# A change to a kernel

A Trainium2 kernel in raw Bass. Each change is traced through the code before it is run; then its result is given, and at the end why.

## The inputs

From the reference program:

~~~python
kernel_name = 'mk_adaln_d1_jaxref_r8_f7d8bc'
~~~

The reference program's inputs, by name, type and shape:

~~~text
L0_attn_x: float32 [16, 512, 128]
L0_attn_Win: float32 [128, 256]
L0_attn_bin_: float32 [256]
L0_attn_Bp: float32 [256, 16]
L0_attn_Cp: float32 [16, 256]
L0_attn_Dp: float32 [256]
L0_attn_Wout: float32 [256, 128]
L0_attn_bout: float32 [128]
L0_ffn_Wr: float32 [128, 8]
L0_ffn_br: float32 [8]
L0_ffn_W1: float32 [8, 128, 512]
L0_ffn_b1: float32 [8, 512]
L0_ffn_g1: float32 [8, 512]
L0_ffn_be1: float32 [8, 512]
L0_ffn_W2: float32 [8, 512, 128]
L0_ffn_b2: float32 [8, 128]
L0_ffn_g2: float32 [8, 128]
L0_ffn_be2: float32 [8, 128]
L0_c: float32 [16, 128]
L0_wmod: float32 [128, 768]
~~~

## The kernel

This version passes the check below. Parts that the changes do not touch are left out, as marked.

~~~python
from contextlib import ExitStack
import concourse.bass as bass
from concourse import mybir
def adaln_ssm_moe_kernel(nc, x_in, win_in, bin_in, bp_in, cp_in, dp_in, wout_in, bout_in, wr_in, br_in,
                         w1_in, b1_in, g1_in, be1_in, w2_in, b2_in, g2_in, be2_in, c_in, wmod_in, out):
    F32, F32R, BF16 = mybir.dt.float32, mybir.dt.float32r, mybir.dt.bfloat16
    I32, U32 = mybir.dt.int32, mybir.dt.uint32
    ALU = mybir.AluOpType
    ACT = mybir.ActivationFunctionType
    AX = mybir.AxisListType.X
    B, L, D = x_in.shape
    P = 128
    J = L // P
    T = B * L
    NT = T // P
    DI, NS = bp_in.shape
    CI = DI // P
    E, _, F = w1_in.shape
    CF = F // P
    TOPK = 2
    EPS = 1e-5
    DECAY = 0.9
    REGION = T + P
    EXPERT_TILES = TOPK * NT + E - 1
    SPARE = E * REGION
    NSPARE = EXPERT_TILES - TOPK * NT
    ROW = D + 2
# ... lines 28 to 30 left out
    ROUND1 = (ROUND1_BATCHES * J * TOPK * P - E * (P - 1)) // P
    ROUND2 = EXPERT_TILES - ROUND1
    assert ROUND1 % 8 == 0 and GROUP_ENDS[-1] == B and max(ROUND1, ROUND2) <= P
    assert D == P and B % 8 == 0 and E * CF == 4 * J * TOPK
# ... lines 35 to 37 left out
    results_d = nc.dram_tensor("expert_results", (TOPK * T, D), F32, kind="Internal").ap()
    results_v = results_d.rearrange("(n p k) d -> p n (k d)", p=P, k=TOPK)
    sums_d = nc.dram_tensor("column_sums", (2, E, D), F32, kind="Internal").ap()
    shifts_d = nc.dram_tensor("expert_shifts", (E, 3 * D), F32, kind="Internal").ap()
    gates_d = nc.dram_tensor("gate_b_rows", (1, B * D), F32, kind="Internal").ap()
    with ExitStack() as ctx:
        def sb(name, shape, dt=F32):
            return ctx.enter_context(nc.sbuf_tensor(name, shape, dt))
        def sem(name):
            return ctx.enter_context(nc.semaphore(name))
# ... lines 48 to 52 left out
        SLOTS = 8
        shifts = sb("shifts", [P, SLOTS, 3 * D])
        shifts_flat = shifts[:].rearrange("p n d -> p (n d)")
# ... lines 56 to 66 left out
        bp = sb("bp", [P, CI, NS])
        cp = sb("cp", [NS, DI])
        cpT = sb("cpT", [P, CI, NS])
        ccol = sb("ccol", [P, CI])
# ... lines 71 to 77 stand in the diff
        cT = sb("cT", [P, B])
        mod = sb("mod", [P, 5, B])
        mod_sign = sb("mod_sign", [P, B])
        mod_abs = sb("mod_abs", [P, B])
# ... lines 82 to 96 left out
        offs = sb("offs", [P, P], I32)
        ident = sb("ident", [P, P])
        before = sb("before", [P, P], BF16)
        ones = sb("ones", [P, P], BF16)
        decay = sb("decay", [P, L])
        eps = sb("eps", [P, 1])
        root_of_eps = sb("root_of_eps", [P, 1])
        iota_e = sb("iota_e", [P, E])
        iota_ei = sb("iota_ei", [P, E], I32)
        base_e = sb("base_e", [P, E])
        token_i = sb("token_i", [P, NT], I32)
        token = sb("token", [P, NT])
        padding = sb("padding", [P, ROW])
        lead = sb("lead", [P, NT])
        n1 = [sb(f"n1_{q}", [P, J, D]) for q in range(2)]
        h1T = [sb(f"h1T_{q}", [P, L]) for q in range(2)]
        xi = [sb(f"xi_{q}", [P, CI, L]) for q in range(2)]
        scan = [sb(f"scan_{q}", [P, L]) for q in range(2)]
        spare_gb = [sb("spare_gb_0", [P, L]), sb("spare_gb_1", [P, L], F32R)]
        b1f = spare_gb[0][0:E, :]
        b1lo = spare_gb[1][0:E, :]
        assert L == F
        mixT_both = sb("mixT_both", [P, 2, L])
        mixT = [mixT_both[:, q, :] for q in range(2)]
# ... lines 121 to 129 left out
        RING = 4
        rows_ring = sb("rows_ring", [P, RING, J, ROW])
        rows = [rows_ring[:, k, :, :] for k in range(RING)]
# ... lines 133 to 135 left out
        hot = [sb(f"hot_{q}", [P, J, TOPK, E]) for q in range(2)]
        hots = [sb(f"hots_{q}", [P, J + 1, E], BF16) for q in range(2)]
        region = sb("region", [P, E], BF16)
        placed = [sb(f"placed_{q}", [P, J, TOPK, E]) for q in range(2)]
        slot = [sb(f"slot_{k}", [P, J, TOPK], I32) for k in range(RING)]
# ... lines 141 to 143 left out
        cnt_i = sb("cnt_i", [P, GROUPS, E], I32)
        nt_i = sb("nt_i", [P, EE], I32)
# ... lines 146 to 162 left out
        tile_e = sb("tile_e", [P, EXPERT_TILES])
        experts = sb("experts", [P, EXPERT_TILES], I32)
        tile_row = sb("tile_row", [P, EXPERT_TILES], I32)
        hrow = [sb(f"hrow_{n}", [P, ROW])[:] for n in range(SLOTS)]
# ... lines 167 to 171 left out
        mve = [sb(f"mve_{q}", [P, 2, 2]) for q in range(2)]
        sde = [sb(f"sde_{q}", [P, 2]) for q in range(2)]
        rse = [sb(f"rse_{q}", [P, 2]) for q in range(2)]
        v0 = [wmod[:, n * D:(n + 1) * D] for n in range(2)]
        v = [sb(f"v_{q}", [P, D]) for q in range(2)]
        sty = [sb(f"sty_{q}", [P, 6]) for q in range(2)]
        vg = [sb(f"vg_{q}", [P, D]) for q in range(2)]
# ... lines 179 to 197 stand in the diff
        idle_rows = rows_ring[:].rearrange("p k j r -> p (k j r)")
        late01 = {11: early01[1],
                  12: idle_rows[:, 0:J * TOPK * D].rearrange("p (j k) -> p j k", j=J),
                  13: idle_rows[:, J * TOPK * D:2 * J * TOPK * D].rearrange("p (j k) -> p j k", j=J),
                  14: mixT_both[:].rearrange("p q l -> p (q l)").rearrange("p (j k) -> p j k", j=J),
                  15: W2[:].rearrange("p e d -> p (e d)")[:, 0:J * TOPK * D].rearrange("p (j k) -> p j k", j=J)}
        late_gb = {11: second_gb[0], 12: second_gb[1], 13: early_gb[1], 14: second_gb[0], 15: early_gb[0]}
        late_total = {b: bank[b % 4][:].rearrange("p (j d) -> p j d", j=J) for b in range(EARLY, LAST)}
        assert EARLY == 11 and LAST == 15 and GROUP_ENDS[-2] == LAST
        XL = B // 2
        x_loaded = [sem(f"x_loaded{n}") for n in range(XL)]
        small_loaded = sem("small_loaded")
        c_loaded, mod_loaded, first_x_loaded = sem("c_loaded"), sem("mod_loaded"), sem("first_x_loaded")
        b1_zeroed, b2_zeroed = sem("b1_zeroed"), sem("b2_zeroed")
# ... lines 212 to 218 stand in the diff
        pool_consts = sem("pool_consts")
        dve_setup, act_setup, pe_setup = sem("dve_setup"), sem("act_setup"), sem("pe_setup")
        gb_stored, gb_loaded, b1_stored = sem("gb_stored"), sem("gb_loaded"), sem("b1_stored")
        (n1_ready, t1_done, h1T_ready, xi0_done, xi1_done, xi0_ready, xi1_ready, z_done,
         scan_ready, mix_ready, mix_done) = [sem(n) for n in (
             "n1_ready", "t1_done", "h1T_ready", "xi0_done", "xi1_done", "xi0_ready", "xi1_ready", "z_done",
             "scan_ready", "mix_ready", "mix_done")]
        (x1_ready, n2_ready, t2_done, h2T_ready, back_done, logit_done, rows_ready, logit_ready, best_ready,
         besti_ready, hot_ready, hots_ready, carry_ready, rank_done, placed_ready, slot_ready,
         ids_ready) = [sem(n) for n in (
# ... lines 229 to 231 left out
        mv_ready, ve_ready, guess_ready, nm_ready = [sem(n) for n in ("mv_ready", "ve_ready", "guess_ready", "nm_ready")]
        newton = [[sem(f"{what}{n}_ready") for what in ("sq", "hv", "rs")] for n in range(2)]
        cube_ready = sem("cube_ready")
        stats_ready, first_stats_ready = sem("stats_ready"), sem("first_stats_ready")
        rows_stored = [sem(f"rows_stored{k}") for k in range(RING)]
        sums_done, sums_copied, sums_stored, sums_loaded, w2_ready = (
            sem("sums_done"), sem("sums_copied"), sem("sums_stored"), sem("sums_loaded"), sem("w2_ready"))
        count_done, counts_ready, table_step, spread_ready, spread_done, table_ready, padding_stored = (
            sem("count_done"), sem("counts_ready"), sem("table_step"), sem("spread_ready"), sem("spread_done"),
            sem("table_ready"), sem("padding_stored"))
        hrow_loaded = [sem(f"hrow_loaded{n}") for n in range(SLOTS)]
        (t3_done, h3hi_ready, h3lo_ready, h_done, r_ready, tr_done, rT_ready, y_done, stf_ready, v0_ready, v_ready, sty_ready,
         vg_ready, vs_ready, y_ready, target_ready) = [sem(n) for n in (
# ... lines 245 to 251 stand in the diff
            sem("late_gb_ready"), sem("late_total_done"), sem("late_out_ready"), sem("last_sum_ready"), sem("last_gb_ready"), sem("last_out_ready"))
        out_stored = sem("out_stored")
        lead_ready, half_gate_ready, gates_ready, last_y_ready = sem("lead_ready"), sem("half_gate_ready"), sem("gates_ready"), sem("last_y_ready")
        early_loaded = [sem(f"early_loaded{q}") for q in range(2)]
        early_y0g_ready, early_sum_ready, early_gb_ready, early_out_ready = (
            sem("early_y0g_ready"), sem("early_sum_ready"), sem("early_gb_ready"), sem("early_out_ready"))
        block = ctx.enter_context(nc.Block())
        PER = 16 * J * TOPK
        def on(i, n):
            return not isinstance(i, int) or 0 <= i < n
        FIRST1, LAST1 = -2, B + 2
        TURN = 8
        FIRST2, LAST2 = -1, EXPERT_TILES + 4
        assert B % RING == 0 and E == B // 2
        def stored(b, k):
            return (b - k) * (PER // RING)
        def norms(s):
            return slice(0 if on(s - 1, EXPERT_TILES) else 1, 2 if on(s - 4, EXPERT_TILES) else 1)
        def run(step, first):
            for s in range(first, LAST1 + 1):
                step(s, s % 2, s // 2, s % RING)
# ... lines 273 to 281 stand in the diff
            return bass.ds(b * J, J)
        @block.sync
        def _(sp):
            sp.dma_start(c_sb[:], c_in).then_inc(c_loaded, 16)
# ... lines 286 to 296 left out
            sp.dma_start(br[:], br_in.rearrange("(o e) -> o e", o=1).broadcast_to([P, E])).then_inc(small_loaded, 16)
# ... lines 298 to 319 left out
            sp.dma_start(shifts_d[:, 0:D].rearrange("(o e) d -> o e d", o=1), w2_sums[0:1, :, :]).then_inc(shifts_stored, 16)
            sp.wait_ge(sums_stored, 16)
            sp.wait_ge(shifts_stored, 16)
            sp.dma_start(means[:, 0:E, :], sums_d[1:2].broadcast_to([P, E, D])).then_inc(sums_loaded, 16)
# ... lines 324 to 326 left out
            sp.dma_start(b1_parts[0:1, :, :].bitcast(F32), b1hi[:].bitcast(F32)).then_inc(b1_stored, 16)
            sp.dma_start(b1_parts[1:2, :, :].bitcast(F32), b1lo[:].bitcast(F32)).then_inc(b1_stored, 16)
# ... lines 329 to 334 left out
            for n in range(2):
                sp.dma_start(shifts_d[:, (1 + n) * D:(2 + n) * D], second_gains[n]).then_inc(shifts_stored, 16)
# ... lines 337 to 339 left out
            starts = [sp.value_load(tile_row[0:1, n:n + 1], min_val=0, max_val=SPARE + (NSPARE - 1) * P) for n in range(SLOTS)]
            for k in range(RING):
                sp.wait_ge(rows_stored[k], stored((ROUND1_BATCHES + RING - 1 - k) // RING * RING + k, k))
            def load_rows(i, n, start):
                sp.dma_start(hrow[n], rows_d[bass.ds(start, P), :]).then_inc(hrow_loaded[n], 16)
# ... lines 345 to 353 stand in the diff
                sp.wait_ge(target_ready, i + 1 - SLOTS)
                load_rows(i, i % SLOTS, start)
                load_shifts(i - SHIFT_LAG)
            for n in range(SLOTS):
                load_rows(n, n, starts[n])
            for n in range(SLOTS - SHIFT_LAG):
# ... lines 360 to 362 left out
            sp.dma_start(gb_rows[:], gates_d.rearrange("o (b d) -> o b d", b=B).broadcast_to([P, B, D])).then_inc(gb_loaded, 16)
            sp.wait_ge(counts_ready, 1)
            for e in range(E):
                n = sp.value_load(cnt_i[0:1, GROUPS - 1, e:e + 1], min_val=0, max_val=T)
                sp.dma_start(rows_d[bass.ds(n + e * REGION, P), :], padding[:]).then_inc(padding_stored, 16)
            for i in range(SLOTS, ROUND1):
                load_next(i)
            sp.wait_ge(table_ready, 2)
            sp.wait_ge(spare_stored, 16 * NSPARE)
            sp.wait_ge(padding_stored, 16 * E)
            for k in range(RING):
# ... lines 374 to 380 stand in the diff
                if b >= 2:
                    sp.wait_ge(early_sum_ready, (b - 1) * J)
                sp.dma_start(early01[b % 2], results_v[:, tiles(b), :]).then_inc(early_loaded[b % 2], 16)
# ... lines 384 to 398 stand in the diff
            sp.wait_ge(early_sum_ready, (EARLY - 1) * J)
            load_late(11)
            for n in range(EXPERT_TILES - SHIFT_LAG, EXPERT_TILES):
                load_shifts(n)
            store_early(EARLY - 2)
# ... lines 404 to 410 left out
            store_early(EARLY - 1)
            def store_late(b):
                sp.wait_ge(late_out_ready, b - EARLY + 1)
# ... lines 414 to 418 left out
            for b in range(EARLY, LAST - 1):
# ... lines 420 to 425 left out
        def _(pool):
            nc.gpsimd.iota(offs[:], pattern=[[1, P]], base=0, channel_multiplier=-1).then_inc(pool_consts, 1)
            nc.gpsimd.iota(iota_ei[:], pattern=[[1, E]], base=0, channel_multiplier=0).then_inc(pool_consts, 1)
            nc.gpsimd.iota(token_i[:], pattern=[[TOPK * P, NT]], base=0, channel_multiplier=TOPK).then_inc(pool_consts, 1)
# ... lines 430 to 446 left out
            def rows_of(b):
                pool.wait_ge(rows_ready, b + 1)
                pool.wait_ge(ids_ready, b + 1)
                pool.wait_ge(slot_ready, b + 1)
                pool.nop(nofuse=True)
            def store_rows(q, n):
                nc.gpsimd.indirect_dma_start(
                    out=rows_d, out_offset=bass.IndirectOffsetOnAxis(ap=slot[q][:, n // TOPK, n % TOPK:n % TOPK + 1], axis=0),
                    in_=rows[q][:, n // TOPK, :], in_offset=None).then_inc(rows_stored[q], 16)
            def store_batch(b, q):
# ... lines 457 to 476 stand in the diff
                else:
# ... lines 478 to 486 stand in the diff
                    pool.wait_ge(gb_loaded, 16)
                if b >= 2:
                    pool.wait_ge(early_out_ready, (b - 2) * J + j + 1)
                nc.gpsimd.tensor_tensor(early_gb[b % 2][:, j:j + 1, :], ysum[b % 2][:, j:j + 1, :], gb_rows[:, b:b + 1, :],
                                        ALU.mult).then_inc(early_gb_ready, 1)
            def early_out_of(b, j):
# ... lines 493 to 526 stand in the diff
        def _(act):
            act.wait_ge(c_loaded, 16)
            nc.scalar.activation(c_act[:], c_sb[:], ACT.Silu).then_inc(act_setup, 1)
            act.wait_ge(dve_setup, SETUP_PADDING)
            for e in range(E):
                ins = nc.scalar.activation(b1_parts[:, e, :], padding[:, 0:1].broadcast_to([P, F]), ACT.Copy)
            ins.then_inc(b1_zeroed, 1)
            def split_b1():
                act.wait_ge(gains_loaded, 48)
                act.wait_ge(dve_setup, SETUP_PADDING)
                nc.scalar.activation(b1hi[:], b1f[:], ACT.Copy).then_inc(act_setup, 1)
                nc.scalar.activation(onesr[:], onesf[:], ACT.Copy).then_inc(act_setup, 1)
            def normalise(b, dst, x_tiles, rs_, nm_, pieces):
                for j in pieces:
                    ins = nc.scalar.activation(dst[:, j:j + 1, :], X[:, bass.ds(b * J + j, 1), :], ACT.Identity,
                                               bias=nm_[:, x_tiles + j:x_tiles + j + 1],
                                               scale=rs_[:, x_tiles + j:x_tiles + j + 1])
                return ins
            def mixer_step(s, q, e, k):
                if on(s - 1, B):
                    act.wait_ge(scan_ready, s)
                    nc.scalar.activation(mixT[1 - q][:], scan[1 - q][:], ACT.Identity, bias=ga_bout[:, bass.ds(s - 1, 1)],
                                         scale=mod[:, 2, bass.ds(s - 1, 1)]).then_inc(mix_ready, 1)
                if on(s, B):
                    act.wait_ge(xi0_done, s + 1)
                    nc.scalar.activation(xi[q][:, 0, :], bank[1][:], ACT.Silu, bias=bcol[:, 0:1]).then_inc(xi0_ready, 1)
                    act.wait_ge(xi1_done, s + 1)
                    nc.scalar.activation(xi[q][:, 1, :], bank[2][:], ACT.Silu, bias=bcol[:, 1:2]).then_inc(xi1_ready, 1)
                if on(s - 2, B):
                    act.wait_ge(t2_done, s - 1)
                    nc.scalar.activation(h2T[q][:], bank[6][:], ACT.Identity, bias=mod[:, 3, bass.ds(s - 2, 1)],
                                         scale=mod[:, 4, bass.ds(s - 2, 1)]).then_inc(h2T_ready, 1)
# ... lines 559 to 561 left out
                if isinstance(s, int) and s == -1:
# ... lines 563 to 566 left out
                if on(s + 1, B):
                    act.wait_ge(t1_done, s + 2)
                    nc.scalar.activation(h1T[1 - q][:], bank[0][:], ACT.Identity, bias=mod[:, 0, bass.ds(s + 1, 1)],
                                         scale=mod[:, 1, bass.ds(s + 1, 1)]).then_inc(h1T_ready, 1)
                if on(s - 1, B):
                    normalise(s - 1, n2[1 - q], 0, rs[q], nm[q], range(J // 2, J)).then_inc(n2_ready, 1)
                if on(s - 2, B):
                    act.wait_ge(back_done, s - 1)
                    k2 = (k - 2) % RING
                    if on(s - 2 - RING, B):
                        act.wait_ge(rows_stored[k2], stored(s - 2, k2))
                    nc.scalar.activation(rows[k2][:, :, 0:D], bank[6][:].rearrange("p (j d) -> p j d", j=J),
                                         ACT.Copy).then_inc(rows_ready, 1)
# ... lines 580 to 588 stand in the diff
                if j == 0:
                    act.wait_ge(early_loaded[b % 2], b // 2 * 16 + 16)
                    if b >= 2:
                        act.wait_ge(early_sum_ready, (b - 1) * J)
                nc.scalar.activation(y0g[b % 2][:, j, :], early01[b % 2][:, j, 0:D], ACT.Copy,
                                     scale=gate[:, 0, b * J + j:b * J + j + 1]).then_inc(early_y0g_ready, 1)
            def late_y0g(b, groups):
# ... lines 596 to 598 left out
                for j in groups:
                    nc.scalar.activation(y0g[b % 2][:, j, :], late01[b][:, j, 0:D], ACT.Copy,
                                         scale=gate[:, 0, b * J + j:b * J + j + 1]).then_inc(early_y0g_ready, 1)
            def expert_step(s, n):
                q = n % 2
# ... lines 604 to 609 stand in the diff
                if on(s - 3, EXPERT_TILES):
                    act.wait_ge(v0_ready, s - 2)
                    if on(s - 5, EXPERT_TILES):
                        act.wait_ge(vg_ready, s - 4)
                    nc.scalar.activation(v[1 - q][:], v0[1 - q], ACT.Relu).then_inc(v_ready, 1)
                if on(s - 1, EXPERT_TILES):
                    act.wait_ge(tr_done, s)
                    nc.scalar.activation(rT[1 - q][:], bank[3 * q][:], ACT.Copy).then_inc(rT_ready, 1)
                if on(s - 6, LAST_SHIFTED):
                    act.wait_ge(vg_ready, s - 5)
# ... lines 620 to 633 stand in the diff
                    late_y0g(EARLY, range(HALF, J))
            run_tiles(expert_step)
            def write_late(b):
                act.wait_ge(late_total_done, b - EARLY + 1)
                nc.scalar.activation(X[:, tiles(b), :], late_total[b], ACT.Copy).then_inc(late_out_ready, 1)
            for b in range(EARLY + 1, LAST):
                late_y0g(b, range(J))
                if b > EARLY + 1:
# ... lines 642 to 648 left out
        def _(dve):
# ... lines 650 to 667 left out
            vec.memset(eps[:], EPS)
# ... lines 669 to 671 left out
            assert done[0] == SETUP_PADDING
            dve.wait_ge(pe_setup, 1)
            mark(vec.tensor_copy(cT[:], bank[0][:, 0:B]))
            assert done[0] == SETUP_CT
            def first_mods():
# ... lines 677 to 679 left out
                vec.tensor_scalar(mod[:, 1, :], m[:, 1, :], 1.0, None, ALU.add)
                vec.tensor_copy(mod[:, 3, :], m[:, 3, :])
                mark(vec.tensor_scalar(mod[:, 4, :], m[:, 4, :], 1.0, None, ALU.add))
                assert done[0] == SETUP_MOD
# ... lines 684 to 686 left out
                vec.tensor_scalar(mod_sign[:], mod_sign[:], -1.0, None, ALU.add)
                mark(vec.tensor_scalar(gb_sign[:], gb_sign[:], -1.0, None, ALU.add))
# ... lines 689 to 694 left out
                assert done[0] == SETUP_GB
            def gains_setup():
# ... lines 697 to 700 left out
                assert done[0] == SETUP_SUMS
                dve.wait_ge(act_setup, 2)
                mark(vec.tensor_tensor(b1lo[:], b1f[:], b1hi[:], ALU.subtract))
                assert done[0] == SETUP_END
# ... lines 705 to 709 left out
            def spread_table(parts):
                ends_, past_, hop_, jump_ = [t[:, 0:parts] for t in (ends, past, hop, jump)]
                link(vec.tensor_tensor_scan(ends_, ones_e[:, 0:parts], nt_f[:, 0:parts], 0.0, ALU.mult, ALU.add))
                vec.tensor_scalar(past_, ends_, own_tile[:], None, ALU.is_le)
                link(vec.scalar_tensor_tensor(hop_, ends_, own_tile[:], jump_, ALU.is_le, ALU.mult))
                vec.tensor_reduce(own_e[:], past_, axis=AX, op=ALU.add)
                link(vec.tensor_reduce(own_hop[:], hop_, axis=AX, op=ALU.add))
                link(vec.scalar_tensor_tensor(own_row[:], own_tile[:], float(P), own_hop[:], ALU.mult, ALU.add))
                if parts > E:
                    vec.tensor_reduce(own_turn[:], past[:, E - 1:parts - E:E], axis=AX, op=ALU.add)
# ... lines 720 to 752 left out
            def mixer_step(s, q, e, k):
# ... lines 754 to 756 left out
                k3 = (k - 3) % RING
                any_norm = on(a, B) or on(b, B)
                if on(a, B):
                    dve.wait_ge(z_done, s)
                    vec.tensor_tensor_scan(scan[p][:], decay[:], bank[3][:], 0.0, ALU.mult, ALU.add).then_inc(scan_ready, 1)
# ... lines 762 to 774 left out
                if on(c, B):
                    dve.wait_ge(logit_done, c + 1)
                    vec.tensor_tensor(logit[p][:], bank[7][:, 0:J * E].rearrange("p (j e) -> p j e", j=J),
                                      br[:].rearrange("p (o e) -> p o e", o=1).broadcast_to([P, J, E]),
                                      ALU.add).then_inc(logit_ready, 1)
# ... lines 780 to 798 left out
                if on(c, B):
# ... lines 800 to 804 left out
                    if on(c - RING, B):
                        dve.wait_ge(rows_stored[k3], stored(c, k3))
                    vec.tensor_copy(rows[k3][:, :, D], token[:, tiles(c)])
                    dve.wait_ge(hot_ready, c + 1)
                    vec.tensor_tensor(hots[p][:, 0:J, :], hot[p][:, :, 0, :], hot[p][:, :, 1, :], ALU.add).then_inc(hots_ready, 1)
                    vec.tensor_copy(rows[k3][:, :, D + 1], besti[p][:, :, 0]).then_inc(ids_ready, 1)
                if on(a, B):
                    xa = X[:, tiles(a), :]
                    dve.wait_ge(mix_done, s)
                    vec.tensor_tensor(xa, xa, bank[5][:].rearrange("p (j d) -> p j d", j=J), ALU.add).then_inc(x1_ready, 1)
# ... lines 815 to 834 left out
                def refine(n):
                    if any_norm:
# ... lines 837 to 840 left out
                        vec.scalar_tensor_tensor(rs[q][:, both], hv[q][:, both] if n else sq[q][:, both], 1.5 * 0.375 if n else 5.0,
                                                 rs[q][:, both], ALU.add, ALU.mult).then_inc(newton[n][2], 1)
# ... lines 843 to 848 left out
                if any_norm:
                    dve.wait_ge(mv_ready, s + 3)
                    vec.tensor_scalar(ve[q][:, both], mv[q][:, both, 1], EPS, None, ALU.add).then_inc(ve_ready, 1)
                if any_norm:
# ... lines 853 to 857 left out
                    vec.tensor_scalar(rs[q][:, both].bitcast(I32), ve[q][:, both].bitcast(I32), -0.5, float(0x5F3759DF),
                                      ALU.mult, ALU.add).then_inc(guess_ready, 1)
                square(0)
                times_v(0)
                if on(c, B):
                    dve.wait_ge(rank_done, c + 1)
                    if isinstance(c, int) and c in GROUP_ENDS[:-1]:
                        vec.tensor_copy(cnt_i[:, GROUP_ENDS.index(c), :], bank[7][:, COUNTS])
                    if isinstance(c, int) and c == ROUND1_BATCHES + 1:
                        write_table(bank[7], 0, ROUND1)
                    vec.tensor_tensor(placed[p][:], hot[p][:],
                                      bank[7][:, J * E:2 * J * E].rearrange("p (j o e) -> p j o e", j=J, o=1)
                                      .broadcast_to([P, J, TOPK, E]), ALU.mult).then_inc(placed_ready, 1)
                cube()
                refine(0)
                if on(c, B):
                    with nc.allow_low_precision(reason="a whole number up to 64"):
                        vec.tensor_reduce(hots[q][:, J, :], hots[p][:].rearrange("p j e -> p e j"), axis=AX,
                                          op=ALU.add).then_inc(carry_ready, 1)
                square(1)
                if on(c, B):
                    dve.wait_ge(placed_ready, c + 1)
                    with nc.allow_low_precision(reason="one whole number below 2**24 and zeros"):
                        vec.tensor_reduce(slot[k3][:], placed[p][:], axis=AX, op=ALU.add).then_inc(slot_ready, 1)
# ... lines 882 to 887 left out
                if on(s - 3, B):
                    if isinstance(s, int) and s == 3:
                        dve.wait_ge(sums_loaded, 16)
                    for m in range(2):
                        n = (s - 3) * 2 + m
                        ins = vec.scalar_tensor_tensor(W2[:, bass.ds(n, 1), :], W2[:, bass.ds(n, 1), :], g1T[:, bass.ds(n, 1)],
                                                       means[:, bass.ds(e - 2 + q, 1), :], ALU.mult, ALU.subtract)
                    ins.then_inc(w2_ready, 1)
                if isinstance(s, int) and c == ROUND1_BATCHES:
                    round1_table()
            mixer_step(FIRST1, 0, FIRST1 // 2, FIRST1 % RING)
# ... lines 899 to 905 left out
            mark(vec.tensor_reduce(ccol[:], cpT[:], axis=AX, op=ALU.add))
            dve.wait_ge(dve_setup, SETUP_GB + 2)
            vec.tensor_scalar(fcol[:], dcol[:], -DECAY, None, ALU.mult)
            mark(vec.tensor_tensor(ecol[:], ccol[:], dcol[:], ALU.add))
# ... lines 910 to 914 left out
            assert done[0] == SETUP_MIX
            mixer_step(FIRST1 + 1, 1, (FIRST1 + 1) // 2, (FIRST1 + 1) % RING)
            gains_setup()
            run(mixer_step, FIRST1 + 2)
# ... lines 919 to 946 stand in the diff
                    if on(s - 7, LAST_SHIFTED):
# ... lines 948 to 958 stand in the diff
                if on(s - 4, EXPERT_TILES):
                    dve.wait_ge(v_ready, s - 3)
                    dve.nop(nofuse=True)
# ... lines 962 to 964 left out
                    dve.nop(nofuse=True)
                    vec.bn_stats(stf[p][:], r[p][:]).then_inc(stf_ready, 1)
                if on(s - 4, EXPERT_TILES):
                    dve.wait_ge(sty_ready, s - 3)
# ... lines 969 to 984 stand in the diff
                    late_sum(EARLY, range(HALF, J))
                if isinstance(s, int) and s == 0:
                    round2_table()
                if isinstance(s, int) and s == 4:
                    all_gates()
                if isinstance(s, int) and s == 2:
                    dve.wait_ge(spread_done, 2)
                    write_table(bank[5], ROUND1, EXPERT_TILES)
                    dve.wait_ge(table_ready, 2)
            def all_gates():
                dve.wait_ge(half_gate_ready, 1)
                vec.tensor_scalar(gate[:, 1, :], gate[:, 0, :], -0.5, 0.5, ALU.mult, ALU.add)
                vec.tensor_scalar(gate[:, 0, :], gate[:, 0, :], 0.5, 0.5, ALU.mult, ALU.add).then_inc(gates_ready, 1)
            def early_sum(b, j):
                dve.wait_ge(early_y0g_ready, b * J + j + 1)
                if b >= 2 and j == 0:
                    dve.wait_ge(early_gb_ready, (b - 1) * J)
                ins = vec.scalar_tensor_tensor(ysum[b % 2][:, j, :], early01[b % 2][:, j, D:2 * D],
                                               gate[:, 1, b * J + j:b * J + j + 1], y0g[b % 2][:, j, :], ALU.mult, ALU.add)
                ins.then_inc(early_sum_ready, 1)
            def late_sum(b, groups):
                for j in groups:
                    dve.wait_ge(early_y0g_ready, b * J + j + 1)
                    if j == 0 and b - 2 < EARLY:
                        dve.wait_ge(early_gb_ready, (b - 1) * J)
                    if j == 0 and b - 2 >= EARLY:
                        dve.wait_ge(late_gb_ready, b - 1 - EARLY)
                    ins = vec.scalar_tensor_tensor(ysum[b % 2][:, j, :], late01[b][:, j, D:2 * D],
                                                   gate[:, 1, b * J + j:b * J + j + 1], y0g[b % 2][:, j, :], ALU.mult, ALU.add)
# ... lines 1014 to 1018 left out
            def late_gb_of(b):
                dve.wait_ge(early_sum_ready, (b + 1) * J)
                if b == EARLY:
                    dve.wait_ge(gb_loaded, 16)
                if b == 13:
                    dve.wait_ge(early_out_ready, (EARLY - 1) * J)
                if b == 14:
                    dve.wait_ge(late_total_done, 1)
                vec.tensor_tensor(late_gb[b], ysum[b % 2][:], gb_rows[:, b:b + 1, :].broadcast_to([P, J, D]),
                                  ALU.mult).then_inc(late_gb_ready, 1)
            late_gb_of(EARLY)
            for b in range(EARLY + 1, LAST):
                late_sum(b, range(J))
                late_gb_of(b)
            dve.wait_ge(early_out_ready, EARLY * J)
            for h in range(2):
# ... lines 1035 to 1038 left out
                vec.tensor_tensor(late_gb[LAST][:, part, :], ysum[LAST % 2][:, part, :],
                                  gb_rows[:, LAST:B, :].broadcast_to([P, HALF, D]), ALU.mult).then_inc(last_gb_ready, 1)
                dve.wait_ge(last_gb_ready, h + 1)
                vec.tensor_tensor(x_part, x_part, late_gb[LAST][:, part, :], ALU.add).then_inc(last_out_ready, 1)
        @block.tensor
        def _(pe):
# ... lines 1045 to 1074 left out
            def mixer_step(s, q, e, k):
# ... lines 1076 to 1110 left out
                if on(s, B):
# ... lines 1112 to 1116 left out
                    mm(bank[3][:, 1:L], wv[:, 1, :], xi[q][:, 1, 0:L - 1], start=False, stop=True).then_inc(z_done, 1)
# ... lines 1118 to 1142 left out
            pe.wait_ge(b1_stored, 32)
# ... lines 1144 to 1150 left out
            def expert_step(s, n):
                q, p = n % 2, 1 - n % 2
                if on(s + 1, EXPERT_TILES):
                    row_slot = (n + 1) % SLOTS
                    pe.wait_ge(hrow_loaded[row_slot], (s + 1 + SLOTS - row_slot) * (16 // SLOTS))
                    tr(bank[6 + p][:, 0:P], hrow[row_slot][:, 0:D], ident[:]).then_inc(t3_done, 1)
                if on(s, EXPERT_TILES):
# ... lines 1158 to 1165 left out
                    mm(h, h3lo[q][:], W1hi[:, bass.ds(e, 1), :], start=False, stop=True).then_inc(h_done, 1)
# ... lines 1167 to 1173 left out
                if on(s - 2, EXPERT_TILES):
# ... lines 1175 to 1177 left out
                    if on(s - 4, EXPERT_TILES):
                        pe.wait_ge(v0_ready, s - 3)
# ... lines 1180 to 1193 left out
            for b in range(EARLY, LAST):
                pe.wait_ge(late_gb_ready, b - EARLY + 1)
# ... lines 1196 to 1215 left out
~~~

## The check

Each version is built for the chip and then run in the instruction-level simulator with its race detector on. The run must end, and the outputs must be finite and agree with the reference within bounds. A version can fail by a data race, a semaphore race, a deadlock, NaN or inf, wrong values, a read of memory that it has not written, or a refusal by the build. The simulator fills memory that was never written with NaN and refuses most reads of bytes that still belong to an earlier tile. The race detector takes semaphore waits and drains, with what follows from them, as order. Queue order serves between TensorE's matmuls and transposes, except in the row-tile case below; on another engine it does not order a compute instruction's write after an earlier compute instruction's read, whatever the distance. It also counts as data races, when nothing orders them, two engines on one PSUM bank and 32-partition quadrant, reads included; two matmuls from different row tiles of one tiling mode into one bank and quadrant; and two Pool instructions in which different Q7 cores both read or both write the same 16 partitions, the cores being counted from each operand's start partition. A wait on an engine's compute instruction covers its earlier compute instructions. Most reads of SBUF or PSUM bytes last written under another tensor's name are refused, padding included.

## Change 1, to the kernel above

~~~diff
--- before.py
+++ after.py
@@ -71,7 +71,7 @@
         ecol = sb("ecol", [P, CI])
         fcol = sb("fcol", [P, CI])
         RESULTS = 8
-        y = [sb(f"y_{q}", [P, D]) for q in range(RESULTS)]
+        y = [sb(f"y_{q}", [P, D])[:] for q in range(RESULTS)]
         setup_rows = [t[0:B, :] for t in y[0:4]]
         c_sb = setup_rows[0]
         c_act = setup_rows[1]
@@ -179,19 +179,40 @@
         VS = 8
         vs = [wmod[:, (2 + n) * D:(3 + n) * D] for n in range(4)] + [sb(f"vs_{n}", [P, D])[:] for n in range(4, VS)]
         second_gains = [t[0:E, :] for t in vs[VS - 2:]]
-        target = [sb(f"target_{n}", [P, 1], I32) for n in range(8)]
+        TARGETS = 32
+        target = [sb(f"target_{n}", [P, 1], I32) for n in range(TARGETS)]
         gate = sb("gate", [P, TOPK, NT])
         COUNTS = slice(2 * J * E, 2 * J * E + E)
         y0g = n1
         ysum = n2
         EARLY_TURN = 6
         EARLY = EXPERT_TILES // 8 + 1 - EARLY_TURN
+        FIRST_COMBINED, LAST_COMBINED = 52, EXPERT_TILES - 3
         LAST = B - 1
         HALF = J // 2
         LAST_SHIFTED = EXPERT_TILES - 5
         def tiles_for(b):
             return GROUP_ENDS[[b < end for end in GROUP_ENDS].index(True)] * J * TOPK + E - 1
-        assert all(tiles_for(b) + 8 <= (EARLY_TURN + b - (b > 0)) * 8 for b in range(EARLY))
+        def piece_tile(b, j):
+            return FIRST_COMBINED + (b * J + j) * (LAST_COMBINED - FIRST_COMBINED) // (EARLY * J - 1)
+        def pieces_at(i):
+            return [(b, j) for b in range(EARLY) for j in range(J) if piece_tile(b, j) == i]
+        assert all(tiles_for(b) + 13 <= piece_tile(b, 0) for b in range(EARLY))
+        WIDE_UNTIL = 32
+        xi_flat = [t[:].rearrange("p c l -> p (c l)") for t in xi]
+        y += [xi_flat[0][:, n * D:(n + 1) * D] for n in range(RESULTS)]
+        mix_flat = mixT_both[:].rearrange("p q l -> p (q l)")
+        shift_rows = [shifts[:, n, :] for n in range(SLOTS)]
+        shift_rows += [of[:, n * 3 * D:(n + 1) * 3 * D] for of in (xi_flat[1], mix_flat) for n in range(2)]
+        shift_rows += [scan[0][:, 0:3 * D], scan[1][:, 0:3 * D], spare_gb[0][:, 0:3 * D], spare_gb[1][:, 0:3 * D].bitcast(F32)]
+        def ring(i):
+            return i % (2 * SLOTS) if i < WIDE_UNTIL else i % SLOTS
+        def pair(i):
+            return ring(i) // 2
+        def pair_uses(i):
+            return sum(pair(m) == pair(i) for m in range(min(i // 2 * 2 + 2, EXPERT_TILES)))
+        def last_user(i):
+            return max((m for m in range(i) if ring(m) == ring(i)), default=None)
         early01 = [t[:].rearrange("p c l -> p (c l)").rearrange("p (j k) -> p j k", j=J) for t in xi]
         early_gb = [t[:, :].rearrange("p (j d) -> p j d", j=J) for t in scan]
         second_gb = [t[:, :].bitcast(F32).rearrange("p (j d) -> p j d", j=J) for t in spare_gb]
@@ -212,7 +233,7 @@
         w1_loaded = [sem(f"w1_loaded{q}") for q in range(2)]
         w2_loaded, gains_loaded, second_gains_loaded, shifts_stored = (
             sem("w2_loaded"), sem("gains_loaded"), sem("second_gains_loaded"), sem("shifts_stored"))
-        shifts_loaded = [sem(f"shifts_loaded{n}") for n in range(SLOTS)]
+        shifts_loaded = [sem(f"pair_of_shifts_loaded{n}") for n in range(SLOTS)]
         b2_loaded = sem("b2_loaded")
         w1hi_ready, w1lo_ready = sem("w1hi_ready"), sem("w1lo_ready")
         spare_stored = sem("spare_stored")
@@ -245,7 +266,7 @@
              "t3_done", "h3hi_ready", "h3lo_ready", "h_done", "r_ready", "tr_done", "rT_ready", "y_done", "stf_ready", "v0_ready",
              "v_ready", "sty_ready", "vg_ready", "vs_ready", "y_ready", "target_ready")]
         mve_ready, sde_ready, rse_ready = sem("mve_ready"), sem("sde_ready"), sem("rse_ready")
-        results_stored = [sem(f"results_stored{n}") for n in range(RESULTS)]
+        results_stored = [sem(f"pair_of_results_stored{n}") for n in range(RESULTS)]
         late_loaded = {b: sem(f"late_loaded{b}") for b in range(EARLY, B)}
         last_half_loaded = sem("last_half_loaded")
         late_gb_ready, late_total_done, late_out_ready, last_sum_ready, last_gb_ready, last_out_ready = (
@@ -273,9 +294,6 @@
         def run_tiles(step):
             for s in range(FIRST2, LAST2 + 1):
                 step(s, s % TURN)
-        def early_batch(s):
-            b = s // TURN - EARLY_TURN if isinstance(s, int) else -1
-            return b if 0 <= b < EARLY else None
         def wide(ap):
             return ap.rearrange("p (o d) -> p o d", o=1)
         def tiles(b):
@@ -345,9 +363,11 @@
             SHIFT_LAG = SLOTS // 2
             def load_shifts(i):
                 e = sp.value_load(experts[0:1, i:i + 1], min_val=0, max_val=E - 1)
-                if i >= SLOTS:
-                    sp.wait_ge(y_ready, i + 1 - SLOTS)
-                sp.dma_start(shifts[:, i % SLOTS, :], shifts_d[bass.ds(e, 1), :].broadcast_to([P, 3 * D])).then_inc(shifts_loaded[i % SLOTS], 16)
+                if i == SLOTS:
+                    sp.wait_ge(b1_stored, 32)
+                if last_user(i) is not None:
+                    sp.wait_ge(y_ready, last_user(i) + 1)
+                sp.dma_start(shift_rows[ring(i)], shifts_d[bass.ds(e, 1), :].broadcast_to([P, 3 * D])).then_inc(shifts_loaded[pair(i)], 16)
             def load_next(i):
                 start = sp.value_load(tile_row[0:1, i:i + 1], min_val=0, max_val=SPARE + (NSPARE - 1) * P)
                 sp.wait_ge(t3_done, i + 1 - SLOTS)
@@ -374,7 +394,8 @@
                 sp.wait_ge(rows_stored[k], stored(B + k, k))
             def results_of(tiles_stored):
                 for n in range(RESULTS):
-                    sp.wait_ge(results_stored[n], 16 * ((tiles_stored + RESULTS - 1 - n) // RESULTS))
+                    last = max(i for i in range(tiles_stored) if pair(i) == n)
+                    sp.wait_ge(results_stored[n], 16 * pair_uses(last))
             def load_early(b):
                 if b == 0 or tiles_for(b) > tiles_for(b - 1):
                     results_of(tiles_for(b))
@@ -384,15 +405,17 @@
             def store_early(b):
                 sp.wait_ge(early_out_ready, (b + 1) * J)
                 sp.dma_start(out_v[:, tiles(b), :], X[:, tiles(b), :]).then_inc(out_stored, 16)
-            for i in range(ROUND1, EARLY_TURN * SLOTS):
+            STORED_AT = {piece_tile(b, 0) + 23: b for b in range(EARLY - 2)}
+            LOADED_AT = {piece_tile(b, 0) + 1: b for b in range(EARLY)}
+            for i in range(ROUND1, EXPERT_TILES):
                 load_next(i)
-            for turn in range(EARLY_TURN, EARLY_TURN + EARLY):
-                for i in range(turn * SLOTS, min((turn + 1) * SLOTS, EXPERT_TILES)):
-                    load_next(i)
-                    if i % SLOTS == (5 if turn == EARLY_TURN else 1):
-                        load_early(turn - EARLY_TURN)
-                if turn - EARLY_TURN >= 2:
-                    store_early(turn - EARLY_TURN - 2)
+                if i in LOADED_AT:
+                    load_early(LOADED_AT[i])
+                if i in STORED_AT:
+                    store_early(STORED_AT[i])
+            for b in range(EARLY - 2):
+                if piece_tile(b, 0) + 23 >= EXPERT_TILES:
+                    store_early(b)
             def load_late(b):
                 results_of(tiles_for(b))
                 sp.dma_start(late01[b], results_v[:, tiles(b), :]).then_inc(late_loaded[b], 16)
@@ -457,20 +480,14 @@
                 rows_of(b)
                 for n in range(J * TOPK):
                     store_rows(q, n)
-            with pool.Fori(0, B // RING - 1) as four:
-                for k in range(RING):
-                    store_batch(four * RING + k, k)
-            for b in range(B - RING, B - 1):
-                store_batch(b, b % RING)
-            rows_of(B - 1)
-            def add_shift(i, n, first):
-                k = n % RESULTS
+            def add_shift(i):
+                k = ring(i)
                 pool.wait_ge(vs_ready, i + 1)
-                if not first:
-                    pool.wait_ge(results_stored[k], (i - k) * (16 // RESULTS))
-                nc.gpsimd.tensor_tensor(wide(y[k][:]), wide(vs[n % VS]), shifts[:, n:n + 1, 2 * D:3 * D], ALU.add).then_inc(y_ready, 1)
-            def store_results(i, n):
-                k = n % RESULTS
+                if last_user(i) is not None:
+                    pool.wait_ge(results_stored[k // 2], 16 * pair_uses(last_user(i)))
+                nc.gpsimd.tensor_tensor(wide(y[k]), wide(vs[i % VS]), wide(shift_rows[k][:, 2 * D:3 * D]), ALU.add).then_inc(y_ready, 1)
+            def store_results(i):
+                k = ring(i)
                 pool.wait_ge(target_ready, i + 1)
                 if i >= LAST_SHIFTED:
                     pool.wait_ge(last_y_ready, i + 1 - LAST_SHIFTED)
@@ -478,9 +495,23 @@
                     pool.wait_ge(y_ready, i + 1)
                 pool.nop(nofuse=True)
                 nc.gpsimd.indirect_dma_start(
-                    out=results_d, out_offset=bass.IndirectOffsetOnAxis(ap=target[n % TURN][:], axis=0),
-                    in_=y[k][:], in_offset=None, bounds_check=TOPK * T - 1, oob_is_err=False,
-                ).then_inc(results_stored[k], 16)
+                    out=results_d, out_offset=bass.IndirectOffsetOnAxis(ap=target[i % TARGETS][:], axis=0),
+                    in_=y[k], in_offset=None, bounds_check=TOPK * T - 1, oob_is_err=False,
+                ).then_inc(results_stored[k // 2], 16)
+            with pool.Fori(0, B // RING - 1) as four:
+                for k in range(RING):
+                    store_batch(four * RING + k, k)
+            for b in range(B - RING, B - 2):
+                store_batch(b, b % RING)
+            rows_of(B - 2)
+            for n in range(J * TOPK):
+                store_rows((B - 2) % RING, n)
+                if n % 2 == 1:
+                    add_shift(n // 2)
+            rows_of(B - 1)
+            for n in range(J * TOPK):
+                store_rows((B - 1) % RING, n)
+                add_shift(J + n)
             def early_gb_of(b, j):
                 pool.wait_ge(early_sum_ready, b * J + j + 1)
                 if b == 0 and j == 0:
@@ -493,34 +524,24 @@
                 x_part = X[:, b * J + j:b * J + j + 1, :]
                 pool.wait_ge(early_gb_ready, b * J + j + 1)
                 nc.gpsimd.tensor_tensor(x_part, x_part, early_gb[b % 2][:, j:j + 1, :], ALU.add).then_inc(early_out_ready, 1)
-            def turn_of_results(turn, count, first):
-                b = early_batch(turn * TURN)
-                for n in range(min(count, LAST_SHIFTED - turn * TURN)):
-                    if b is not None and n % 2 == 0:
-                        early_gb_of(b, n // 2)
-                    if b is not None and n % 2 == 1:
-                        if count == TURN:
-                            early_out_of(b, n // 2)
-                        else:
-                            early_gb_of(b, 1)
-                    add_shift(turn * TURN + n, n, first and n < RESULTS)
-                    if first and n < J * TOPK - PACED:
-                        store_rows((B - 1) % RING, PACED + n)
-                    if n > 0 or not first:
-                        store_results(turn * TURN + n - 1, (n - 1) % TURN)
-            PACED = 6
-            for n in range(PACED):
-                if n > 0:
-                    pool.wait_ge(h_done, n)
-                store_rows((B - 1) % RING, n)
-            turn_of_results(0, TURN, True)
-            for turn in range(1, EXPERT_TILES // TURN):
-                turn_of_results(turn, TURN, False)
-            turn_of_results(EXPERT_TILES // TURN, EXPERT_TILES % TURN, False)
-            for i in range(LAST_SHIFTED - 1, EXPERT_TILES):
-                store_results(i, i % TURN)
-                if i < LAST_SHIFTED + 1:
-                    early_gb_of(EARLY - 1, i - LAST_SHIFTED + 3)
+            ADDED = J + J * TOPK
+            for i in range(J):
+                store_results(i)
+            for i in range(ADDED, ADDED + ADDED // 2):
+                add_shift(i)
+                for n in range(2):
+                    store_results(J + 2 * (i - ADDED) + n)
+            BEHIND = ADDED + ADDED // 2
+            for i in range(BEHIND, LAST_SHIFTED):
+                for b, j in pieces_at(i):
+                    early_gb_of(b, j)
+                for b, j in pieces_at(i - 1):
+                    if b < EARLY - 1:
+                        early_out_of(b, j)
+                add_shift(i)
+                if i == BEHIND:
+                    store_results(i - 2)
+                store_results(i - 1)
             for j in range(J):
                 early_out_of(EARLY - 1, j)
         @block.scalar
@@ -580,9 +601,10 @@
                 if isinstance(s, int) and s == -1:
                     split_b1()
             run(mixer_step, FIRST1)
-            act.wait_ge(lead_ready, 1)
-            nc.scalar.activation(gate[:, 0, :], lead[:], ACT.Tanh, scale=0.5).then_inc(half_gate_ready, 1)
-            nc.scalar.activation(root_of_eps[:], eps[:], ACT.Sqrt)
+            def half_gates():
+                act.wait_ge(lead_ready, 1)
+                nc.scalar.activation(gate[:, 0, :], lead[:], ACT.Tanh, scale=0.5).then_inc(half_gate_ready, 1)
+                nc.scalar.activation(root_of_eps[:], eps[:], ACT.Sqrt)
             def early_y0g(b, j):
                 if b == 0 and j == 0:
                     act.wait_ge(gates_ready, 1)
@@ -604,6 +626,8 @@
                 if on(s + 1, EXPERT_TILES):
                     act.wait_ge(t3_done, s + 2)
                     nc.scalar.activation(h3hi[1 - q][:], bank[7 - q][:, 0:P], ACT.Copy).then_inc(h3hi_ready, 1)
+                if s == -1:
+                    half_gates()
                 if on(s, EXPERT_TILES):
                     act.wait_ge(h_done, s + 1)
                     nc.scalar.activation(r[q][:], bank[1 + q][:], ACT.Relu).then_inc(r_ready, 1)
@@ -620,14 +644,13 @@
                     act.wait_ge(rse_ready, s - 2)
                     if on(s - 6 - VS, EXPERT_TILES):
                         act.wait_ge(y_ready, s - 5 - VS)
-                    nc.scalar.activation(vs[(n - 6) % VS], vg[q][:], ACT.Copy, scale=rse[q][:, 1:2]).then_inc(vs_ready, 1)
+                    nc.scalar.activation(vs[(s - 6) % VS], vg[q][:], ACT.Copy, scale=rse[q][:, 1:2]).then_inc(vs_ready, 1)
                 if on(s - 1, EXPERT_TILES) or on(s - 4, EXPERT_TILES):
                     both = norms(s)
                     act.wait_ge(mve_ready, s)
                     nc.scalar.activation(sde[q][:, both], mve[q][:, both, 1], ACT.Sqrt, bias=eps[:]).then_inc(sde_ready, 1)
-                b = early_batch(s)
-                if b is not None and n % 2 == 0:
-                    early_y0g(b, n // 2)
+                for b, j in pieces_at(s):
+                    early_y0g(b, j)
                 if s == EXPERT_TILES + 1:
                     late_y0g(EARLY, range(HALF))
                 if s == EXPERT_TILES + 2:
@@ -919,28 +942,28 @@
             dve.wait_ge(best_ready, B)
             vec.tensor_tensor(lead[:], best[:, :, 0], best[:, :, 1], ALU.subtract).then_inc(lead_ready, 1)
             dve.wait_ge(table_ready, 1)
-            def target_of(i, n, first):
+            def target_of(i, n):
                 dve.wait_ge(hrow_loaded[n], (i + SLOTS - n) * (16 // SLOTS))
-                if not first:
-                    dve.wait_ge(results_stored[n % RESULTS], (i - SLOTS - n % RESULTS) * (16 // RESULTS) + 16)
-                vec.scalar_tensor_tensor(target[n][:], hrow[n][:, D + 1:D + 2], tile_e[:, i:i + 1],
+                if i >= TARGETS:
+                    dve.wait_ge(results_stored[pair(i - TARGETS)], 16 * pair_uses(i - TARGETS))
+                vec.scalar_tensor_tensor(target[i % TARGETS][:], hrow[n][:, D + 1:D + 2], tile_e[:, i:i + 1],
                                          hrow[n][:, D:D + 1], ALU.not_equal, ALU.add).then_inc(target_ready, 1)
-            def last_y(i, p, n5):
-                k = i % RESULTS
+            def last_y(i, p):
+                k = ring(i)
                 dve.wait_ge(vg_ready, i + 1)
                 dve.wait_ge(rse_ready, i + 4)
-                dve.wait_ge(results_stored[k], (i - k) * (16 // RESULTS))
-                vec.scalar_tensor_tensor(wide(y[k][:]), wide(vg[p][:]), rse[p][:, 1:2], shifts[:, n5:n5 + 1, 2 * D:3 * D],
+                dve.wait_ge(results_stored[k // 2], 16 * pair_uses(last_user(i)))
+                vec.scalar_tensor_tensor(wide(y[k]), wide(vg[p][:]), rse[p][:, 1:2], wide(shift_rows[k][:, 2 * D:3 * D]),
                                          ALU.mult, ALU.add).then_inc(last_y_ready, 1)
             def expert_step(s, n):
                 q, p = n % 2, 1 - n % 2
                 if on(s - 3, EXPERT_TILES):
-                    n3 = (n - 3) % SLOTS
+                    k3 = ring(s - 3)
                     dve.wait_ge(y_done, s - 2)
-                    dve.wait_ge(shifts_loaded[n3], ((s - 3) // SLOTS + 1) * 16)
+                    dve.wait_ge(shifts_loaded[pair(s - 3)], 16 * pair_uses(s - 3))
                     dve.wait_ge(rse_ready, s - 2)
                     vec.scalar_tensor_tensor(wide(v0[p]), wide(bank[4 + p][:, 0:D]), rse[q][:, 0:1],
-                                             shifts[:, n3:n3 + 1, 0:D], ALU.mult, ALU.add).then_inc(v0_ready, 1)
+                                             wide(shift_rows[k3][:, 0:D]), ALU.mult, ALU.add).then_inc(v0_ready, 1)
                 if on(s - 2, EXPERT_TILES) or on(s - 5, EXPERT_TILES):
                     both = norms(s - 1)
                     dve.wait_ge(sde_ready, s - 1)
@@ -948,11 +971,10 @@
                         dve.wait_ge(vs_ready, s - 6)
                     vec.reciprocal(rse[p][:, both], sde[p][:, both]).then_inc(rse_ready, 1)
                 if on(s - 5, EXPERT_TILES):
-                    n5 = (n - 5) % SLOTS
-                    vec.scalar_tensor_tensor(wide(vg[p][:]), wide(v[p][:]), mve[p][:, 1, 0:1], shifts[:, n5:n5 + 1, D:2 * D],
+                    vec.scalar_tensor_tensor(wide(vg[p][:]), wide(v[p][:]), mve[p][:, 1, 0:1], wide(shift_rows[ring(s - 5)][:, D:2 * D]),
                                              ALU.subtract, ALU.mult).then_inc(vg_ready, 1)
                     if s - 5 >= LAST_SHIFTED:
-                        last_y(s - 5, p, n5)
+                        last_y(s - 5, p)
                 if on(s + 1, EXPERT_TILES):
                     dve.wait_ge(h3hi_ready, s + 2)
                     vec.tensor_tensor(h3lo[p][:], bank[6 + p][:, 0:P], h3hi[p][:], ALU.subtract).then_inc(h3lo_ready, 1)
@@ -969,16 +991,15 @@
                     dve.nop(nofuse=True)
                     ins = vec.bn_aggr(mve[q][:, 1, :], sty[q][:])
                 if on(s - 3, EXPERT_TILES):
-                    target_of(s - 3, (n - 3) % SLOTS, not on(s - 3 - SLOTS, EXPERT_TILES))
+                    target_of(s - 3, (n - 3) % SLOTS)
                 if on(s - 1, EXPERT_TILES):
                     dve.wait_ge(stf_ready, s)
                     dve.nop(nofuse=True)
                     ins = vec.bn_aggr(mve[q][:, 0, :], stf[p][:])
                 if on(s - 1, EXPERT_TILES) or on(s - 4, EXPERT_TILES):
                     ins.then_inc(mve_ready, 1)
-                b = early_batch(s)
-                if b is not None and n % 2 == 1:
-                    early_sum(b, n // 2)
+                for b, j in pieces_at(s - 1):
+                    early_sum(b, j)
                 if s == EXPERT_TILES + 2:
                     late_sum(EARLY, range(HALF))
                 if s == EXPERT_TILES + 3:
~~~

### Trace

1. Hunks in order.
 - `y` entries become APs.
 - `target` grows from 8 to 32. New: `piece_tile`, `pieces_at`, `ring`, `pair`, `pair_uses`, `last_user`. `y` gains 8 entries on `xi[0]`; `shift_rows` gains 8 on `xi[1]`, `mixT_both`, `scan` and `spare_gb`.
 - The `shifts_loaded` and `results_stored` semaphores are now one per pair of ring entries. `early_batch` goes.
 - SP: `load_shifts` uses the ring, `results_of` uses pairs, and early loads and stores move to `LOADED_AT` and `STORED_AT`.
 - - Pool: `add_shift` and `store_results` are rewritten, the batch 14 and 15 row stores interleave with `add_shift`, `turn_of_results` is replaced, and the tail loop goes.
 - ACT: `half_gates` moves into step -1, early pieces follow `pieces_at(s)`.
 - DVE: `target_of`, `last_y`, v0, vg and `early_sum` use the new indices.

2. Constants. EARLY == 11 and LAST == 15 give B = 16, so E = 8. EARLY = EXPERT_TILES // 8 - 5 gives a quotient of 16, and EXPERT_TILES = 32*J + 7, so J = 4 and EXPERT_TILES = 135. D = 128, L = 512, LAST_SHIFTED = 130, NT = 64. `early01` with k = 2*D makes xi 1024 wide, so `xi_flat[0]` holds 8 rows of 128; two shift rows of 384 fit in 1024 and one in 512. There are 16 entries of each.

3. The assert `tiles_for(b) + 13 <= piece_tile(b, 0)`. The starts for b = 0..10 are 52, 59, 66, 74, 81, 89, 96, 104, 111, 118, 126. The old assert bounded `tiles_for` by 40, 40, 48, 56, 64, 72, 80, 88, 96, 104, 112. The new bounds are 39, 46, 53, 61, 68, 76, 83, 91, 98, 105, 113. Only b = 0 tightens, and `tiles_for` is 7 modulo 8, hence at most 39. The assert holds.

4. Can two DMAs sharing a pair semaphore satisfy a wait wrongly? Tiles 0 and 1 share `results_stored[0]`. `add_shift(16)` waits for 16 * pair_uses(0) = 32, both stores in full, and the next increments on it (stores 16 and 17) follow that wait on Pool. `add_shift(32)`: last user 16, count 0, 1, 16, 17, so 64. `add_shift(40)`: last user 32, value 96. The Trainium skill's DMA page warns that a shared semaphore can fill from a later DMA; here each wait asks for the full total of everything issued so far. The DVE wait in `target_of(32)` is for 32, a total Pool also awaited before going beyond it. Closed. `shifts_loaded` has the same pairing: the load of 16 waits `y_ready` 1, and v0 of tile 0 asks for 32 from loads 0 and 1. Load 16 cannot precede y_ready 1, which follows v0 of tile 0. For tile 1, its v0 wait of 32 was already met by DVE's wait for tile 0. Closed.

5. New aliases. Does `load_shifts(8)` into `xi[1]` overtake mixer readers? It is called in `load_next(12)`, after `wait_ge(t3_done, 5)`; those transposes stand after the PE mixer steps, and a wait on an engine's compute instruction covers its earlier compute instructions. PE's last mixer reads follow ACT's writes of `xi` and `mixT`, and `mixT` follows `scan`. Rows 14 and 15 replace `b1f` and `b1lo`: `if i == SLOTS: sp.wait_ge(b1_stored, 32)` covers the DMA reads. `y[8]` on `xi[0]` is written after `vs_ready` 9, likewise past the mixer. The early load into `xi[0]` follows `results_of`, whose pairs 4 to 7 include stores 24 to 31. Closed.

6. Does Pool stall between row stores? `add_shift(0)` stands inside batch 14's stores. DVE and ACT wait in the mixer only for batch c - 4, so batch 15 needs batch 11, stored already. Tile 11's vs comes at ACT step 17, which needs tile 18's transpose; that load belongs to the round 1 loads if ROUND1 is above 18. The definition of ROUND1_BATCHES is left out, so this stays open as a possible earlier stall, not as a finding.

7. Pool's stores by hand.
 - `for i in range(J): store_results(i)` issues 0..3.
 - ADDED = 12. i = 12..17 adds 12..17 and stores 4..15.
 - BEHIND = 18. At i = 18, stores 16 and 17.
 - i = 19: store 18. i = 60: store 59. Last i = 129: `store_results(i - 1)` stores 128.
 After the loop comes only `for j in range(J): early_out_of(EARLY - 1, j)`. The removed loop `for i in range(LAST_SHIFTED - 1, EXPERT_TILES): store_results(...)` has no replacement. Tiles 129..134 are never stored, and nobody consumes `last_y_ready`. The hunk is contiguous, with no left-out line between.

8. The combined pieces by hand. Piece n stands at 52 + n*80//43. n = 0: 52; n = 20: 89; n = 40: 126; n = 41: 128; n = 42: 130; n = 43: 132. Pool's loop ends at i = 129, so `early_gb_of` runs for n = 0..41 only, 42 increments of `early_gb_ready`. The removed tail also held `early_gb_of(EARLY - 1, i - LAST_SHIFTED + 3)` for j = 2 and 3, and nothing takes its place.

9. What waits on them? `early_out_of(10, 0)` waits for 41 and `early_out_of(10, 1)` for 42, both met. `early_out_of(10, 2)` executes `pool.wait_ge(early_gb_ready, b * J + j + 1)` = 43. The semaphore's only incrementer is `early_gb_of` on Pool; DVE uses `late_gb_ready` instead. It stays at 42, so Pool waits for ever. `early_out_ready` stops at 42. SP's `store_early(EARLY - 1)` needs 44, and DVE's `dve.wait_ge(early_out_ready, EARLY * J)` needs 44. Independently, a load for batch 15 through `results_of(135)` would want the totals of tiles 128..134, whose stores do not exist.

10. Does something fail before? DVE side: `target_of(134)` waits for the store of 102, and `last_y(134)` for that of 126 and its partner 127, all issued. SP's `results_of(127)` asks at most for tile 127, issued. Mid-run, load of piece (0, 0) is after `load_next(53)`; it wants stores up to tile 39, and Pool stores that at i = 40, which needs ACT step 46, before ACT's block at step 52. `store_early(0)` comes at i = 75, far behind the pieces' i = 59. `vs[(s - 6) % VS]` equals the old index. `half_gates` at s = -1 comes before DVE's `all_gates` at s = 4. No stop or unordered access appears on this path.

11. Weighing. The certain fault is the missing Pool tail: a wait for 43 on a semaphore that only reaches 42, on every schedule, with six result stores absent besides. The ring, pair counts and aliases close on the printed lines. The forecast is a hang near the end of the expert phase, found by the simulator as a deadlock.

Verdict before the run: it deadlocks (chance of passing: 2 in 100).

### Result

The version deadlocked.

~~~text
DeadlockException: Deadlock detected!
simulate(): machine quiescent with 30 timeline(s) still parked — deadlock:
  core 0 I-13593: parked on SemWait { wait: SyncWait { sync_type: semaphore, id: 252, ant_name: Some("early_gb_ready"), wait_mode: sem_ge_imm, wait_value: Some(44), wait_reg: None }, receive_overhead_ns: 7 }
  core 0 I-23057: parked on SemWait { wait: SyncWait { sync_type: semaphore, id: 237, ant_name: Some("late_gb_ready"), wait_mode: sem_ge_imm, wait_value: Some(2), wait_reg: None }, receive_overhead_ns: 29 }
[cut]
~~~

## Trying a fix

Steps 7 to 9 found this: `early_gb_ready` stops at 42. The 44 fits DVE's `late_sum(12)`, (12 - 1) * 4; `late_gb_ready` 2 is PE at b = 12. Pool's 43 is not printed; the message is cut. Pool needs both pieces and stores 129 to 134.

~~~diff
--- before.py
+++ after.py
@@ -542,4 +542,8 @@
                 if i == BEHIND:
                     store_results(i - 2)
+                store_results(i - 1)
+            for i in range(LAST_SHIFTED, EXPERT_TILES + 1):
+                for b, j in pieces_at(i):
+                    early_gb_of(b, j)
                 store_results(i - 1)
             for j in range(J):
~~~

The tail runs i = 130 to 135: pieces at 130 and 132 bring `early_gb_ready` to 44, and stores 129 to 134 each come once. `last_y(134)` needs the stores of 126 and 127, already issued, so no new cycle appears. `pair_uses` caps the unpaired tile 134 correctly. The remaining risk is a race in the late combination that the deadlock hid, since some of its lines are left out; a pass is likely. Chance of passing: 87 in 100.

The patched version passed the check.

The pass confirms that the added tail ends the hang and that no second fault stood behind it in the simulator; the patched version was not run on a chip. It cures the fault: the two missing pieces and the six missing stores are issued, no wait is loosened, and the rings, pair semaphores and interleaving stay. Extending the main loop, with `add_shift` guarded by `i < LAST_SHIFTED`, would serve too.

## Why change 1 failed

The deciding rule comes from the code: the increments that the program makes on a semaphore must add up to at least the value of each wait on it. The kernel before the change had a tail that made the missing calls after Pool's last `add_shift`. The Trainium skill's page on debugging hangs lists an unsatisfiable semaphore wait as a cause, so a chip would hang too (not run).

The trace in hindsight. The forecast was right. Steps 7 and 8 decided it. Step 9 found Pool's wait but left out DVE's in `late_sum(12)`.

Step 9 is false in "tiles 128..134, whose stores do not exist": step 7 itself has 128 stored at i = 129. Step 10 is false in "the pieces' i = 59": batch 0's last piece is at 57 and its output add at i = 58.

Step 4 is false in "each wait asks for the full total of everything issued so far". `target_of(72)` asks for 128, the total through tiles 40 and 41, when store 48 may be issued already. It is safe because `add_shift(48)` waited for the same 128 first: an uncounted increment ordered after the counted ones does not race.

Step 6 left open whether Pool stalls earlier, because the definition of ROUND1_BATCHES is left out. The patched version keeps that interleaving and passed, which settles this point for the simulator only.

To carry over. When a scheduling loop is rewritten, count what its calls add to each semaphore over the new range, check that pieces placed at or past its end are still issued, and compare the total with every wait on that semaphore on all engines.
